# Prologue rebalanced: two more weight-magnitude sums and half of the first delta·u product moved to the Vector engine

A Trainium2 kernel in raw Bass, reviewed for correctness before it was run.

## The reference

~~~python
import numpy as np
import jax
import jax.numpy as jnp
def _softmax(x, axis=-1):
    return jax.nn.softmax(x, axis=axis)
def _gelu(x):
    return jax.nn.gelu(x, approximate=True)
def _silu(x):
    return jax.nn.silu(x)
def _sigmoid(x):
    return jax.nn.sigmoid(x)
def _layernorm(x, axis=-1, eps=1e-05):
    m = jnp.mean(x, axis=axis, keepdims=True)
    v = jnp.var(x, axis=axis, keepdims=True)
    return (x - m) / jnp.sqrt(v + eps)
def _scatter_add(tgt, idx, src, axis=0):
    return tgt.at[idx].add(src)
def _segment_sum(src, seg, n):
    return jax.ops.segment_sum(src, seg, n)
kernel_name = 'mk_seq_preln_d1_jaxref_r4_ad0c8f'
def setup_inputs(seed: int=0):
    np.random.seed(seed)
    _w = jnp.asarray
    def _L0_attn_setup():
        import jax, jax.numpy as jnp
        import numpy as np
        DT_RANK = 64
        D_STATE = 16
        def _selective_scan(u, delta, A, Bm, Cm):
            deltaA = jnp.exp(delta[..., None] * A[None, None])
            deltaB_u = delta[..., None] * Bm[:, :, None, :] * u[..., None]
            def step(h, inp):
                dA, dBu, c = inp
                h = dA * h + dBu
                y = jnp.einsum('bdn,bn->bd', h, c)
                return (h, y)
            b, l, d = u.shape
            h0 = jnp.zeros((b, d, A.shape[1]), dtype=u.dtype)
            xs = (jnp.moveaxis(deltaA, 1, 0), jnp.moveaxis(deltaB_u, 1, 0), jnp.moveaxis(Cm, 1, 0))
            _, ys = jax.lax.scan(step, h0, xs)
            return jnp.moveaxis(ys, 0, 1)
        key = jax.random.key(seed)
        ks = jax.random.split(key, 6)
        B, L, Di = (2, 512, 512)
        x = jax.random.normal(ks[0], (B, L, Di), dtype=jnp.float32)
        W_xproj = jax.random.normal(ks[1], (DT_RANK + 2 * D_STATE, Di), dtype=jnp.float32) * Di ** (-0.5)
        W_dt = jax.random.uniform(ks[2], (Di, DT_RANK), dtype=jnp.float32, minval=-DT_RANK ** (-0.5), maxval=DT_RANK ** (-0.5))
        dt = jnp.exp(jax.random.uniform(ks[3], (Di,), dtype=jnp.float32) * (np.log(0.1) - np.log(0.001)) + np.log(0.001))
        b_dt = dt + jnp.log(-jnp.expm1(-dt))
        A_log = jnp.log(jnp.broadcast_to(jnp.arange(1, D_STATE + 1, dtype=jnp.float32), (Di, D_STATE)))
        D_param = jnp.ones((Di,), dtype=jnp.float32)
        return {'x': x, 'W_xproj': W_xproj, 'W_dt': W_dt, 'b_dt': b_dt, 'A_log': A_log, 'D_param': D_param}
    _L0_attn_in = _L0_attn_setup()
    def _L0_ffn_setup():
        import jax, jax.numpy as jnp
        import numpy as np
        EPS = 1e-06
        Q_B = 128.0
        def layer_norm(x):
            mean = jnp.mean(x, axis=-1, keepdims=True)
            var = jnp.var(x, axis=-1, keepdims=True)
            return (x - mean) / jnp.sqrt(var + EPS)
        def absmax_quant(x):
            gamma = jnp.max(jnp.abs(x), axis=-1, keepdims=True)
            x_hat = jnp.clip(x * Q_B / gamma, -Q_B + EPS, Q_B - EPS)
            return x_hat * gamma / Q_B
        def ternarize_weights(w):
            gamma = jnp.mean(jnp.abs(w))
            return jnp.sign(jnp.round(w / (gamma + EPS))) * gamma
        def bitlinear(x, w):
            xn = layer_norm(x)
            x_hat = xn + jax.lax.stop_gradient(absmax_quant(xn) - xn)
            w_hat = w + jax.lax.stop_gradient(ternarize_weights(w) - w)
            return jnp.einsum('bsd,od->bso', x_hat, w_hat)
        key = jax.random.key(seed)
        k1, k2, k3 = jax.random.split(key, 3)
        B, S, D = (4, 512, 512)
        x = jax.random.normal(k1, (B, S, D), dtype=jnp.float32)
        w_fc = jax.random.normal(k2, (4 * D, D), dtype=jnp.float32) / np.sqrt(D)
        w_proj = jax.random.normal(k3, (D, 4 * D), dtype=jnp.float32) / np.sqrt(4 * D)
        return {'x': x, 'w_fc': w_fc, 'w_proj': w_proj}
    _L0_ffn_in = _L0_ffn_setup()
    _d = {'L0_attn_x': _L0_attn_in['x'], 'L0_attn_W_xproj': _L0_attn_in['W_xproj'], 'L0_attn_W_dt': _L0_attn_in['W_dt'], 'L0_attn_b_dt': _L0_attn_in['b_dt'], 'L0_attn_A_log': _L0_attn_in['A_log'], 'L0_attn_D_param': _L0_attn_in['D_param'], 'L0_ffn_w_fc': _L0_ffn_in['w_fc'], 'L0_ffn_w_proj': _L0_ffn_in['w_proj']}
    _x0 = _d['L0_attn_x']
    _d['L0_attn_x'] = jax.random.normal(jax.random.fold_in(jax.random.key(seed), 1), (4, 1024, 512), dtype=_x0.dtype)
    del _x0
    return _d
def reference(L0_attn_x, L0_attn_W_xproj, L0_attn_W_dt, L0_attn_b_dt, L0_attn_A_log, L0_attn_D_param, L0_ffn_w_fc, L0_ffn_w_proj):
    def _L0_attn_ref(x, W_xproj, W_dt, b_dt, A_log, D_param):
        import jax, jax.numpy as jnp
        import numpy as np
        DT_RANK = 64
        D_STATE = 16
        def _selective_scan(u, delta, A, Bm, Cm):
            deltaA = jnp.exp(delta[..., None] * A[None, None])
            deltaB_u = delta[..., None] * Bm[:, :, None, :] * u[..., None]
            def step(h, inp):
                dA, dBu, c = inp
                h = dA * h + dBu
                y = jnp.einsum('bdn,bn->bd', h, c)
                return (h, y)
            b, l, d = u.shape
            h0 = jnp.zeros((b, d, A.shape[1]), dtype=u.dtype)
            xs = (jnp.moveaxis(deltaA, 1, 0), jnp.moveaxis(deltaB_u, 1, 0), jnp.moveaxis(Cm, 1, 0))
            _, ys = jax.lax.scan(step, h0, xs)
            return jnp.moveaxis(ys, 0, 1)
        x_dbl = jnp.einsum('bld,ed->ble', x, W_xproj)
        dlt = x_dbl[..., :DT_RANK]
        Bm = x_dbl[..., DT_RANK:DT_RANK + D_STATE]
        Cm = x_dbl[..., DT_RANK + D_STATE:]
        delta = jax.nn.softplus(jnp.einsum('blr,dr->bld', dlt, W_dt) + b_dt)
        A = -jnp.exp(A_log.astype(jnp.float32))
        y = _selective_scan(x, delta, A, Bm, Cm)
        return y + x * D_param[None, None, :]
    def _L0_ffn_ref(x, w_fc, w_proj):
        import jax, jax.numpy as jnp
        import numpy as np
        EPS = 1e-06
        Q_B = 128.0
        def layer_norm(x):
            mean = jnp.mean(x, axis=-1, keepdims=True)
            var = jnp.var(x, axis=-1, keepdims=True)
            return (x - mean) / jnp.sqrt(var + EPS)
        def absmax_quant(x):
            gamma = jnp.max(jnp.abs(x), axis=-1, keepdims=True)
            x_hat = jnp.clip(x * Q_B / gamma, -Q_B + EPS, Q_B - EPS)
            return x_hat * gamma / Q_B
        def ternarize_weights(w):
            gamma = jnp.mean(jnp.abs(w))
            return jnp.sign(jnp.round(w / (gamma + EPS))) * gamma
        def bitlinear(x, w):
            xn = layer_norm(x)
            x_hat = xn + jax.lax.stop_gradient(absmax_quant(xn) - xn)
            w_hat = w + jax.lax.stop_gradient(ternarize_weights(w) - w)
            return jnp.einsum('bsd,od->bso', x_hat, w_hat)
        h = bitlinear(x, w_fc)
        h = jax.nn.gelu(h, approximate=False)
        return bitlinear(h, w_proj)
    x = L0_attn_x
    x = x + _L0_attn_ref(_layernorm(x, axis=-1), L0_attn_W_xproj, L0_attn_W_dt, L0_attn_b_dt, L0_attn_A_log, L0_attn_D_param)
    x = x + _L0_ffn_ref(_layernorm(x, axis=-1), L0_ffn_w_fc, L0_ffn_w_proj)
    return x
_drawn_inputs = setup_inputs
def setup_inputs(seed=0):
    import zlib
    import numpy as np
    out = dict(_drawn_inputs(seed))
    spreads = {'L0_attn_D_param': (1.0, 0.2)}
    factors = {}
    for name, (base, spread) in spreads.items():
        noise = np.random.default_rng([zlib.crc32(name.encode()), seed]).standard_normal(out[name].shape)
        drawn = base * np.exp(spread * noise) if base else spread * noise
        out[name] = jnp.asarray(drawn.astype(out[name].dtype))
    for name, factor in factors.items():
        out[name] = (out[name] * factor).astype(out[name].dtype)
    return out
~~~

## The kernel before

This version passed the check below.

Parts that the change does not touch are left out, as marked.

~~~python
from contextlib import ExitStack
import concourse.bass as bass
from concourse import mybir
ALU = mybir.AluOpType
ACT = mybir.ActivationFunctionType
AX = mybir.AxisListType
F32 = mybir.dt.float32
F16 = mybir.dt.float16
P = 128
LN_EPS = 1e-5
BIT_EPS = 1e-6
QB = 128.0
def build(nc, x, wx_t, wdt_t, b_dt, a_log, d_param, w_pieces, out):
    B, L, D = x.shape
    NS = a_log.shape[2]
    R = wdt_t.shape[0]
    ONE = R + 2 * NS
    WP, _, F = w_pieces.shape
    ND = D // P
    CH = 512
    NT = CH // P
    HALVES = L // CH
    STEPS = NS * ND
    FC = F // P
    NB = F // 512
    TILES = B * L // P
    XRING = 4
    BS = 3
    CG = 4
    BEHIND = 3
    LAG = 5
    DVE_ADD, DVE_STATS, DVE_U, DVE_W, DVE_LN, DVE_SKIP = 3, [0, 1, 2, 4], 8, 12, 43, 53
    SOFT_AT = [31, 32, 33, 33, 34, 35, 37, 38, 39, 39, 40, 41] + [DVE_LN + k for k in range(4)]
    POOL_RSTD, POOL_DU = 6, 46
    PE_SKIP, PE_U, PE_DC, PE_B, PE_Z, PE_DU = 3, [10, 12, 14, 16], [16, 18, 20, 22], 26, [27, 29, 34, 36], [51, 53, 54, 55]
    ACT_LN = 45
    xc = x.rearrange("b l d -> (b l) d").rearrange("(c a p) d -> p c a d", p=P, a=NT)
    oc = out.rearrange("b l d -> (b l) d").rearrange("(i p) d -> p i d", p=P)
    x1_dram = nc.dram_tensor("x1_dram", (B * L, D), F32).ap()
    x1c = x1_dram.rearrange("(c a p) d -> p c a d", p=P, a=NT)
    x1i = x1_dram.rearrange("(i p) d -> p i d", p=P)
    c_dram = nc.dram_tensor("c_dram", (B * HALVES, NS, CH), F32).ap()
    with ExitStack() as ctx:
        def sb(name, shape, dt=F32):
            return ctx.enter_context(nc.sbuf_tensor(name, shape, dt))
        def ps(name, shape, dt=F32):
            return ctx.enter_context(nc.psum_tensor(name, shape, dt))
        def sem(name):
            return ctx.enter_context(nc.semaphore(name))
        ident = sb("ident", [P, P])
        ones = sb("ones", [P, P])
        wx = sb("wx", [P, ND, ONE])
        wdt = sb("wdt", [P, D])
        dpar = sb("dpar", [P, ND])
        neg_a = sb("neg_a", [P, ND, NS])
        w = sb("w", [P, WP, F], F16)
        wsum = sb("wsum", [P, WP])
        gam = sb("gam", [P, 2])
        thr = sb("thr", [P, WP])
        nthr = sb("nthr", [P, WP])
        mhalf = sb("mhalf", [P, 4])
        ln_eps = sb("ln_eps", [P, 4])
# ... lines 63 to 67 left out
        xb = sb("xb", [P, NT, D])
        s1 = sb("s1", [P, NT * D])
        xt = s1[:, :].rearrange("p (i d) -> p i d", i=XRING)
        raw = sb("raw", [P, F])
        ut = sb("ut", [P, ND, CH])
        delta = sb("delta", [P, 2, ND, CH])
        dut = sb("dut", [P, 2, NT, D])
        s2 = [dut[:, k].rearrange("p a d -> p (a d)") for k in range(2)]
        dc = sb("dc", [P, CH])
        bt = sb("bt", [P, 2, NT, NS])
        bs = sb("bs", [P, BS, NT, D])
        da = sb("da", [P, 4, CH])
        hh = sb("hh", [P, 4, CH])
        pp = sb("pp", [P, 4, CH])
        hst = sb("hst", [P, STEPS])
        st6 = sb("st6", [P, NT, 6])
        mv = sb("mv", [P, NT, 2])
        rs = sb("rs", [P, NT])
        cb = sb("cb", [P, CG, NS // CG * CH])
        y = ps("y", [P, NT, 512])
        dbu = ps("dbu", [P, 2, 512])
# ... lines 89 to 91 left out
        xb_in = sem("xb_in")
        sum_in = [sem(f"sum_in{k}") for k in range(WP)]
        raw_in = sem("raw_in")
        const_ready = sem("const_ready")
        id_ready = sem("id_ready")
        prep = sem("prep")
        abs_done = [sem(f"abs_done{k}") for k in range(2)]
        gam_psum = sem("gam_psum")
        gam_ready = sem("gam_ready")
# ... lines 101 to 109 left out
        c_stored = sem("c_stored")
        cb_in = [sem(f"cb_in{k}") for k in range(CG)]
        absz_ready = sem("absz_ready")
        ud_ready = sem("ud_ready")
        e_ready = sem("e_ready")
        l_ready = sem("l_ready")
        dchain = sem("dchain")
        du_ready = sem("du_ready")
        skip_done = sem("skip_done")
        bs_ready = sem("bs_ready")
# ... lines 120 to 128 left out
        AUXN = 14
        AUXF = 10
        BTR0, SCAN0, PROD0, RTR0, AUX0 = 8, 4, 4, 4, 2
        assert HALVES == 2
        LAST = B * HALVES - 1
        def is_first(c):
            return isinstance(c, int) and c == 0
        def has_next(c):
# ... lines 137 to 140 left out
        def chunks(eng, chunk):
            chunk(0, 0, 0)
            with eng.Fori(0, B - 1) as b:
                chunk(b * HALVES + 1, 1, b)
                chunk(b * HALVES + 2, 0, b + 1)
            chunk(LAST, 1, B - 1)
        with nc.Block() as block:
            @block.sync
            def _(sp):
                sp.dma_start(xa[:, :, :], xc[:, 0]).then_inc(xa_in, 16)
                sp.dma_start(wx[:, :, :], wx_t.rearrange("(a p) e -> p a e", p=P)).then_inc(w_in, 16)
                sp.dma_start(dpar[:, :], d_param).then_inc(w_in, 16)
                sp.dma_start(neg_a[:, :, :], a_log).then_inc(w_in, 16)
                sp.wait_ge(id_ready, 4)
                sp.dma_start(wdt[0:R, :], wdt_t).then_inc(w_in, 16)
                sp.dma_start(wdt[ONE:ONE + 1, :], b_dt).then_inc(w_in, 16)
                for k in range(WP):
                    if k >= CG:
                        sp.wait_ge(abs_done[0], k - CG + 1)
                    sp.dma_start(cb[:, k % CG, :], w_pieces[k]).then_inc(sum_in[k], 16)
                sp.dma_start(xb[:, :, :], xc[:, 0]).then_inc(xb_in, 16)
                sp.wait_ge(u_ready, 1)
                sp.dma_start(xa[:, :, :], xc[:, 1]).then_inc(xa_in, 16)
                def store_c(c):
                    sp.wait_ge(aux_free, c * AUXF + (AUX0 + 5))
                    sp.dma_start(c_dram[bass.ds(c, 1)].rearrange("o n t -> (o n) t"), dc[R:R + NS, :]).then_inc(c_stored, 16)
                    sp.wait_ge(c_stored, c * 16 + 16)
                def spread_c(c, g):
                    rows = c_dram[bass.ds(c, 1), g * (NS // CG):(g + 1) * (NS // CG), :]
                    sp.dma_start(cb[:, g, :], rows.rearrange("o n t -> (o n t)").partition_broadcast(P)).then_inc(cb_in[g], 16)
                store_c(0)
                sp.wait_ge(abs_done[1], WP - CG)
                for g in range(CG):
                    spread_c(0, g)
                def batch(b, more):
                    for h in range(HALVES):
                        c = b * HALVES + h
                        nxt = h + 1 < HALVES or more
                        sp.wait_ge(tern_done, c * NT + NT)
                        sp.dma_start(raw[:, :], w_pieces[bass.ds(c, 1)].rearrange("o p f -> (o p) f")).then_inc(raw_in, 16)
                        if more:
                            sp.wait_ge(u_ready, c + 2)
                            sp.dma_start(xa[:, :, :], xc[:, bass.ds(c + 2, 1)]).then_inc(xa_in, 16)
                        if nxt:
                            store_c(c + 1)
                            for g in range(CG):
                                sp.wait_ge(prod_done, c * STEPS + (PROD0 + (g + 1) * STEPS // CG))
                                spread_c(c + 1, g)
                        if not has_next(c):
                            sp.wait_ge(aux_full, B * HALVES * AUXN)
                            for i in range(XRING):
                                sp.dma_start(xt[:, i:i + 1], x1i[:, i:i + 1]).then_inc(xt_in[i], 16)
                        sp.wait_ge(x1_added, c * NT + 2 * NT)
                        sp.dma_start(x1c[:, bass.ds(c, 1)], xb[:, :, :]).then_inc(x1_out, 16)
                        if nxt:
                            sp.wait_ge(x1_out, c * 16 + 16)
                            sp.dma_start(xb[:, :, :], xc[:, bass.ds(c + 1, 1)]).then_inc(xb_in, 16)
                with sp.Fori(0, B - 1) as b:
                    batch(b, True)
                batch(B - 1, False)
            @block.gpsimd
            def _(pool):
                nc.gpsimd.memset(ident[:, :], 0.0).then_inc(id_ready, 1)
                nc.gpsimd.memset(ones[:, :], 1.0).then_inc(id_ready, 1)
                nc.gpsimd.memset(dc[:, :], 1.0).then_inc(id_ready, 1)
                nc.gpsimd.memset(wdt[:, :], 0.0).then_inc(id_ready, 1)
                nc.gpsimd.memset(mhalf[:, :], -0.5).then_inc(const_ready, 1)
                nc.gpsimd.memset(ln_eps[:, :], LN_EPS).then_inc(const_ready, 1)
                nc.gpsimd.memset(bit_eps[:, :], BIT_EPS).then_inc(const_ready, 1)
                nc.gpsimd.memset(inv_f[:, :], 1.0 / F).then_inc(const_ready, 1)
                pool.wait_ge(id_ready, 4)
                nc.gpsimd.affine_select(out=ident[:, :], in_=ident[:, :], compare_op=ALU.not_equal, fill=1.0,
                                        base=0, pattern=[[-1, P]], channel_multiplier=1).then_inc(id_ready, 1)
                pool.wait_ge(const_ready, 4)
                def rstd(c):
                    pool.wait_ge(mv_ready, c + 1)
                    nc.gpsimd.tensor_tensor(rs[:, :], mv[:, :, 1], ln_eps[:, :], ALU.add).then_inc(ve_ready, 1)
                    pool.wait_ge(ve_ready, c + 1)
                    nc.gpsimd.tensor_tensor(rs[:, :], rs[:, :], mhalf[:, :], ALU.pow).then_inc(rs_ready, 1)
                def du(c, h, a):
                    pool.wait_ge(dchain, c * 16 + (13 + a))
                    nc.gpsimd.tensor_tensor(s1[:, a * CH:(a + 1) * CH], delta[:, h, a], ut[:, a], ALU.mult).then_inc(du_ready, 1)
                rstd(0)
                for a in range(ND):
                    du(0, 0, a)
                pool.sem_inc(prod_done, PROD0)
                def chunk(c, h, b):
                    nxt = has_next(c)
                    for s in range(STEPS):
                        if nxt and s == POOL_RSTD:
                            rstd(c + 1)
                        if nxt and POOL_DU <= s < POOL_DU + ND:
                            du(c + 1, 1 - h, s - POOL_DU)
                        n = s // ND
                        per = NS // CG
                        if s % (ND * per) == 0:
                            pool.wait_ge(cb_in[n // per], c * 16 + 16)
                        pool.wait_ge(scan_done, c * STEPS + (SCAN0 + s + 1))
                        pool.wait_ge(rtr_done, c * STEPS + (s + 1))
                        nc.gpsimd.tensor_tensor(pp[:, s % 4], hh[:, s % 4], cb[:, n // per, n % per * CH:(n % per + 1) * CH],
                                                ALU.mult).then_inc(prod_done, 1)
                chunks(pool, chunk)
            @block.scalar
            def _(act):
                def magnitudes(k):
                    act.wait_ge(sum_in[k], 16)
                    nc.scalar.activation(w[:, k], cb[:, k % CG, :], ACT.Abs, accum_out=wsum[:, k:k + 1]).then_inc(abs_done[1], 1)
                def evac_ut(c, a):
                    act.wait_ge(skip_done, c + 1)
                    act.wait_ge(aux_full, c * AUXN + (a + 1))
                    nc.scalar.activation(ut[:, a], aux[:, a % 2], ACT.Copy).then_inc(aux_free, 1)
                def evac_dc(c):
                    act.wait_ge(aux_full, c * AUXN + 5)
                    if not isinstance(c, int) or c > 0:
                        act.wait_ge(c_stored, c * 16)
                    nc.scalar.activation(dc[0:ONE, :], aux[0:ONE, 0], ACT.Copy).then_inc(aux_free, 1)
                def evac_bt(c, h):
                    act.wait_ge(aux_full, c * AUXN + 6)
                    nc.scalar.activation(bt[:, h], aux[:, 1].rearrange("p (a n) -> p a n", a=NT)[:, :, R + NS:ONE],
                                         ACT.Copy).then_inc(aux_free, 1)
                def abs_z(c, h, a):
                    act.wait_ge(aux_full, c * AUXN + (7 + a))
                    nc.scalar.activation(s2[h][:, a * CH:(a + 1) * CH], aux[:, a % 2], ACT.Abs).then_inc(absz_ready, 1)
                def exp_z(c, h, a):
                    act.wait_ge(absz_ready, c * ND + (a + 1))
                    nc.scalar.activation(s1[:, a * CH:(a + 1) * CH], s2[h][:, a * CH:(a + 1) * CH], ACT.Exp,
                                         scale=-1.0).then_inc(e_ready, 1)
                def log_z(c):
                    act.wait_ge(dchain, c * 16 + 11)
                    nc.scalar.activation(s1[:, :], s1[:, :], ACT.Ln, bias=1.0).then_inc(l_ready, 1)
                def scale_b(h, n, t):
                    i = nc.scalar.activation(bs[:, (n + h) % BS, t], dut[:, h, t], ACT.Copy, scale=bt[:, h, t, n:n + 1])
                    if t == NT - 1:
                        i.then_inc(bs_ready, 1)
                def evac_dut(c, h, t):
                    act.wait_ge(aux_full, c * AUXN + (11 + t))
                    nc.scalar.activation(dut[:, h, t], aux[:, t % 2], ACT.Copy).then_inc(aux_free, 1)
                act.sem_inc(aux_free, AUX0)
                for a in range(ND):
                    evac_ut(0, a)
                evac_dc(0)
                evac_bt(0, 0)
                for a in range(ND):
                    abs_z(0, 0, a)
                    exp_z(0, 0, a)
                log_z(0)
                act.wait_ge(w_in, 5 * 16)
                nc.scalar.activation(neg_a[:, :, :], neg_a[:, :, :], ACT.Exp).then_inc(prep, 1)
                for k in range(CG, WP):
                    magnitudes(k)
                for t in range(NT):
                    evac_dut(0, 0, t)
                act.wait_ge(aux_free, AUX0 + AUXF)
                for t in range(NT):
                    scale_b(0, 0, t)
                def chunk(c, h, b):
                    nxt = has_next(c)
                    for s in range(STEPS):
                        n, a = divmod(s, ND)
                        if nxt:
                            k = s - LAG
                            if k in PE_U:
                                evac_ut(c + 1, PE_U.index(k))
                            if k == PE_DC[-1]:
                                evac_dc(c + 1)
                            if k == PE_B:
                                evac_bt(c + 1, 1 - h)
                            if k in PE_Z:
                                abs_z(c + 1, 1 - h, PE_Z.index(k))
                            if k - 1 in PE_Z:
                                exp_z(c + 1, 1 - h, PE_Z.index(k - 1))
                            if s == ACT_LN:
                                log_z(c + 1)
                            if k in PE_DU:
                                evac_dut(c + 1, 1 - h, PE_DU.index(k))
                        act.wait_ge(scan_done, c * STEPS + (s + 1))
                        nc.scalar.activation(da[:, s % 4], delta[:, h, a], ACT.Exp,
                                             scale=neg_a[:, a, n:n + 1]).then_inc(exp_ready, 1)
                        if n + 1 < NS:
                            if a == 0:
                                act.wait_ge(btr_done, c * STEPS + (s + BTR0 - (0 if s == 0 and h == 0 else 4)))
                            scale_b(h, n + 1, a)
                        elif nxt:
# ... lines 324 to 330 left out
            def _(pe):
# ... lines 332 to 335 left out
                def make_ut(c, a):
                    pe.wait_ge(u_ready, c + 1)
                    pe.wait_ge(aux_free, c * AUXF + (a + 1))
                    for t in range(NT):
                        i = nc.tensor.transpose(aux[:, a % 2, t * P:(t + 1) * P],
                                                s1[:, t * D + a * P:t * D + (a + 1) * P], ident[:, :])
                    i.then_inc(aux_full, 1)
                def make_dc(c, a):
                    if a == 0:
                        pe.wait_ge(aux_free, c * AUXF + (AUX0 + 3))
                    if a == ND - 1:
                        pe.wait_ge(aux_free, c * AUXF + (AUX0 + 4))
                    i = nc.tensor.matmul(aux[0:ONE, 0], wx[:, a], ut[:, a], start=(a == 0), stop=(a == ND - 1))
                    if a == ND - 1:
                        i.then_inc(aux_full, 1)
                def make_bt(c):
                    pe.wait_ge(aux_free, c * AUXF + (AUX0 + 5))
                    for t in range(NT):
                        i = nc.tensor.transpose(aux[:, 1, t * P:(t + 1) * P], dc[:, t * P:(t + 1) * P], ident[:, :])
                    i.then_inc(aux_full, 1)
                def make_z(c, a):
                    if a < 2:
                        pe.wait_ge(aux_free, c * AUXF + (AUX0 + 5 + a))
                    else:
                        pe.wait_ge(dchain, c * 16 + 3 * (a - 1))
                    nc.tensor.matmul(aux[:, a % 2], wdt[:, a * P:(a + 1) * P], dc[:, :],
                                     start=True, stop=True).then_inc(aux_full, 1)
                def make_dut(c, t):
                    pe.wait_ge(du_ready, c * ND + ND)
                    if t >= 2:
                        pe.wait_ge(aux_free, c * AUXF + (AUX0 + 5 + t))
                    for a in range(ND):
                        i = nc.tensor.transpose(aux[:, t % 2, a * P:(a + 1) * P],
                                                s1[:, a * CH + t * P:a * CH + (t + 1) * P], ident[:, :])
                    i.then_inc(aux_full, 1)
                for a in range(ND):
                    make_ut(0, a)
                pe.wait_ge(w_in, 5 * 16)
                for a in range(ND):
                    make_dc(0, a)
                make_bt(0)
                for a in range(ND):
                    make_z(0, a)
                for t in range(NT):
                    make_dut(0, t)
                pe.wait_ge(abs_done[0], CG)
                pe.wait_ge(abs_done[1], WP - CG)
                nc.tensor.matmul(y[:, 0, 0:WP], ones[:, :], wsum[:, :], start=True, stop=True).then_inc(gam_psum, 1)
                pe.wait_ge(prep, 2)
                pe.wait_ge(gam_ready, 1)
                def chunk(c, h, b):
                    nxt = has_next(c)
                    def spread_b(s):
                        n, a = divmod(s, ND)
                        pe.wait_ge(bs_ready, c * NS + (n + 1))
                        pe.wait_ge(scan_done, c * STEPS + (SCAN0 + s - 1))
                        for t in range(NT):
                            i = nc.tensor.transpose(dbu[:, s % 2, t * P:(t + 1) * P],
                                                    bs[:, (n + h) % BS, t, a * P:(a + 1) * P], ident[:, :])
                        i.then_inc(btr_done, 1)
                    def skip():
                        pe.wait_ge(ud_ready, c * ND + ND)
                        for t in range(NT):
                            pe.wait_ge(x1_added, c * NT + (t + 1))
                            for a in range(ND):
                                i = nc.tensor.matmul(y[:, t, a * P:(a + 1) * P], ut[:, a, t * P:(t + 1) * P],
                                                     ident[:, :], is_transpose=True, start=(a == 0), stop=False,
                                                     skip_group_check=True)
                        i.then_inc(skip_done, 1)
                    def gather(c, s):
                        n, a = divmod(s, ND)
                        pe.wait_ge(prod_done, c * STEPS + (PROD0 + s + 1))
                        for t in range(NT):
                            i = nc.tensor.matmul(y[:, t, a * P:(a + 1) * P], pp[:, s % 4, t * P:(t + 1) * P],
                                                 ident[:, :], is_transpose=True, start=False,
                                                 stop=(s == STEPS - 1), skip_group_check=True)
                        i.then_inc(rtr_done, 1)
                    for s in range(STEPS):
# ... lines 414 to 416 left out
                        if s >= BEHIND:
                            gather(c, s - BEHIND)
                        elif not is_first(c):
                            gather(c - 1, s - BEHIND + STEPS)
                        if nxt:
# ... lines 422 to 436 left out
            def _(dve):
# ... lines 438 to 447 left out
                        i = nc.vector.bn_aggr(mv[:, t], st6[:, t])
                    i.then_inc(mv_ready, 1)
                def normalise(c, t):
                    if t == 0:
                        dve.wait_ge(rs_ready, c + 1)
                        if not isinstance(c, int) or c > 0:
                            dve.wait_ge(aux_full, c * AUXN)
                    i = nc.vector.tensor_scalar(s1[:, t * D:(t + 1) * D], xa[:, t], mv[:, t, 0:1], rs[:, t:t + 1],
                                                ALU.subtract, ALU.mult)
                    if t == NT - 1:
                        i.then_inc(u_ready, 1)
                def softplus(c, h, k):
                    a, op = divmod(k, 3) if k < 3 * ND else (k - 3 * ND, 3)
                    z = delta[:, h, a]
                    e = s1[:, a * CH:(a + 1) * CH]
                    r = s2[h][:, a * CH:(a + 1) * CH]
                    if op == 0:
                        dve.wait_ge(e_ready, c * ND + (a + 1))
                        i = nc.vector.tensor_scalar(r, e, 1.0, 1.0, ALU.add, ALU.subtract)
                    if op == 1:
                        dve.wait_ge(dchain, c * 16 + (3 * a + 1))
                        i = nc.vector.tensor_tensor(r, e, r, ALU.subtract)
                    if op == 2:
                        dve.wait_ge(dchain, c * 16 + (3 * a + 2))
                        i = nc.vector.scalar_tensor_tensor(z, aux[:, a % 2], 0.0, r, ALU.max, ALU.add)
                    if op == 3:
                        dve.wait_ge(dchain, c * 16 + (3 * a + 3))
                        dve.wait_ge(l_ready, c + 1)
                        i = nc.vector.tensor_tensor(z, z, e, ALU.add)
                    i.then_inc(dchain, 1)
                def scale_u(c, a):
                    dve.wait_ge(du_ready, c * ND + (a + 1))
                    nc.vector.tensor_scalar(ut[:, a], ut[:, a], dpar[:, a:a + 1], None, ALU.mult).then_inc(ud_ready, 1)
                def add_x(c):
                    dve.wait_ge(xb_in, c * 16 + 16)
                    dve.wait_ge(rtr_done, c * STEPS + (RTR0 + STEPS))
                    for t in range(NT):
                        nc.vector.tensor_tensor(xb[:, t], y[:, t], xb[:, t], ALU.add).then_inc(x1_added, 1)
                def ternarise(c, k):
                    q, second = divmod(k, 2)
                    if k == 0:
                        dve.wait_ge(raw_in, c * 16 + 16)
                    r = raw[:, q * CH:(q + 1) * CH]
                    o = w[:, bass.ds(c, 1), q * CH:(q + 1) * CH].rearrange("p o f -> p (o f)")
                    if not second:
                        nc.vector.tensor_scalar(o, r, nthr[:, bass.ds(c, 1)], None, ALU.is_lt).then_inc(below_done, 1)
                    else:
                        dve.wait_ge(below_done, c * NT + (q + 1))
                        nc.vector.scalar_tensor_tensor(o, r, thr[:, bass.ds(c, 1)], o, ALU.is_gt,
                                                       ALU.subtract).then_inc(tern_done, 1)
                for t in range(NT):
                    stats(0, t)
                aggregate(0)
                for t in range(NT):
                    normalise(0, t)
                for k in range(CG):
                    dve.wait_ge(sum_in[k], 16)
                    nc.vector.tensor_reduce(wsum[:, k:k + 1], cb[:, k], AX.X, ALU.add,
                                            apply_absolute_value=True).then_inc(abs_done[0], 1)
                for k in range(16):
                    softplus(0, 0, k)
                dve.wait_ge(prep, 1)
                nc.vector.tensor_scalar(neg_a[:, :, :], neg_a[:, :, :], -1.0, None, ALU.mult).then_inc(prep, 1)
                for a in range(ND):
                    scale_u(0, a)
                dve.wait_ge(gam_psum, 1)
                nc.vector.tensor_reduce(gsum[:, :], y[:, 0, 0:WP].rearrange("p (k q) -> p k q", k=2), AX.X,
                                        ALU.add).then_inc(gam_ready, 1)
                dve.wait_ge(gam_ready, 1)
                nc.vector.tensor_scalar(gam[:, :], gsum[:, :], 1.0 / (D * F), None, ALU.mult).then_inc(gam_ready, 1)
                dve.wait_ge(gam_ready, 2)
                for k in range(WP):
                    i = nc.vector.tensor_scalar(thr[:, k:k + 1], gam[:, k // CG:k // CG + 1], BIT_EPS, 0.5, ALU.add, ALU.mult)
                i.then_inc(gam_ready, 1)
                dve.wait_ge(gam_ready, 3)
                nc.vector.tensor_scalar(nthr[:, :], thr[:, :], -1.0, None, ALU.mult).then_inc(gam_ready, 1)
                dve.wait_ge(gam_ready, 4)
                dve.sem_inc(scan_done, SCAN0)
                dve.sem_inc(x1_added, NT)
                dve.sem_inc(tern_done, NT)
                def chunk(c, h, b):
                    nxt = has_next(c)
                    if h > 0:
                        dve.wait_ge(state_saved, b * NS + NS)
                    for s in range(STEPS):
                        n, a = divmod(s, ND)
                        if s == DVE_ADD and not is_first(c):
                            add_x(c - 1)
                        if nxt:
                            if s in DVE_STATS:
                                stats(c + 1, DVE_STATS.index(s))
                            if s == DVE_STATS[-1] + 1:
                                aggregate(c + 1)
# ... lines 541 to 555 left out
                        nc.vector.tensor_tensor_scan(hh[:, s % 4], da[:, s % 4], dbu[:, s % 2],
                                                     hst[:, s:s + 1] if h > 0 else 0.0,
                                                     ALU.mult, ALU.add).then_inc(scan_done, 1)
                        if h + 1 < HALVES and a == ND - 1:
                            dve.wait_ge(scan_done, c * STEPS + (SCAN0 + s + 1))
                            nc.vector.tensor_copy(hst[:, n * ND:(n + 1) * ND], hh[:, :, CH - 1]).then_inc(state_saved, 1)
                chunks(dve, chunk)
                add_x(LAST)
        cf = cb[:, :, :].rearrange("p g f -> p (g f)")
        hb = cf[:, 0:2 * F].rearrange("p (r f) -> p r f", r=2)
        hi = cf[:, 2 * F:3 * F].bitcast(F16).rearrange("p (r f) -> p r f", r=2)
# ... lines 567 to 572 left out
        w1 = w[:, 0:ND, :]
        w2 = w[:, ND:WP, :].rearrange("p g (q d) -> p (g q) d", q=4)
        tiny = sb("tiny", [P, 4, 24])
        xst6 = sb("xst6", [P, 6])
# ... lines 577 to 597 left out
        HT = FC // 4
        TPT = 1 + HT
        G = 4
        AHEAD = 3
        RES0 = 2
        XMEAN, XVAR, XA, XK, XMAX = range(5)
        HSUM, HNEG, HSQ, HA, HK, HMAX = 5, 9, 10, 11, 12, 13
        RX, QX, SX, RH, SH = 14, 15, 16, 17, 18
        def missed(i):
            return max(0, i - (TILES - AHEAD)) if isinstance(i, int) else 0
        def t_of_x(i):
            return i if isinstance(i, int) and i < AHEAD else (i - AHEAD) * TPT + (AHEAD + HT)
        def t_of_h(i, k):
            return i * TPT + (AHEAD + k - missed(i))
# ... lines 612 to 615 left out
        with nc.Block() as block:
# ... lines 617 to 634 left out
            def _(pool):
# ... lines 636 to 640 left out
                def scale_x(i, j, base, n):
                    count[0] = n
                    var, r, q = (tiny[:, j, k:k + 1] for k in (XVAR, RX, QX))
                    pool.wait_ge(xmax_ready, i + 1)
                    link(nc.gpsimd.tensor_tensor(r, var, ln_eps[:, 0:1], ALU.add), base)
                    link(nc.gpsimd.tensor_tensor(r, r, mhalf[:, 0:1], ALU.pow), base)
                    link(nc.gpsimd.tensor_tensor(q, r, r, ALU.mult), base)
                    link(nc.gpsimd.tensor_tensor(q, q, var, ALU.mult), base)
                    link(nc.gpsimd.tensor_tensor(q, q, bit_eps[:, :], ALU.add), base)
                    link(nc.gpsimd.tensor_tensor(q, q, mhalf[:, 0:1], ALU.pow), base)
                    link(nc.gpsimd.tensor_tensor(r, r, q, ALU.mult), base)
                    link(nc.gpsimd.tensor_tensor(r, r, tiny[:, j, XA:XA + 1], ALU.mult), base)
                    nc.gpsimd.tensor_tensor(tiny[:, j, SX:SX + 1], r, gam[:, 0:1], ALU.mult).then_inc(sx_ready, 1)
                    return count[0]
                def scale_h(i, j, base, n):
# ... lines 656 to 658 left out
                    pool.wait_ge(squared, i + 1)
                    link(nc.gpsimd.tensor_tensor(r, tiny[:, j, HSQ:HSQ + 1], inv_f[:, :], ALU.mult), base)
                    link(nc.gpsimd.tensor_tensor(r, r, bit_eps[:, :], ALU.add), base)
                    link(nc.gpsimd.tensor_tensor(r, r, mhalf[:, 0:1], ALU.pow), base)
                    link(nc.gpsimd.tensor_tensor(r, r, tiny[:, j, HA:HA + 1], ALU.mult), base)
                    nc.gpsimd.tensor_tensor(tiny[:, j, SH:SH + 1], r, gam[:, 1:2], ALU.mult).then_inc(sh_ready, 1)
                    return count[0]
                n = 0
# ... lines 667 to 805 left out
            def _(dve):
# ... lines 807 to 813 left out
                def quantise_x(i, j, base, n, freed):
# ... lines 815 to 822 left out
                    link(nc.vector.tensor_scalar(q, xt[:, j], t[:, XMEAN:XMEAN + 1], None, ALU.subtract), base)
                    link(nc.vector.tensor_reduce(t[:, XMAX:XMAX + 1], q, AX.X, ALU.max, apply_absolute_value=True), base)
                    nc.vector.tensor_scalar(t[:, XA:XA + 1], t[:, XMAX:XMAX + 1], 1.0 / QB, None,
                                            ALU.mult).then_inc(xmax_ready, 1)
                    dve.wait_ge(xmax_ready, i + 1)
                    link(nc.vector.reciprocal(t[:, XK:XK + 1], t[:, XA:XA + 1]), base)
                    nc.vector.tensor_scalar(q, q, t[:, XK:XK + 1], QB, ALU.mult, ALU.min).then_inc(xq_ready, 1)
                    return count[0]
                def quantise_h(i, j, base, n):
# ... lines 832 to 834 left out
                    dve.wait_ge(centred, i + 1)
                    link(nc.vector.tensor_reduce(t[:, HMAX:HMAX + 1], h, AX.X, ALU.max, apply_absolute_value=True), base)
                    nc.vector.tensor_scalar(t[:, HA:HA + 1], t[:, HMAX:HMAX + 1], 1.0 / QB, None,
                                            ALU.mult).then_inc(hmax_ready, 1)
                    dve.wait_ge(hmax_ready, i + 1)
                    link(nc.vector.reciprocal(t[:, HK:HK + 1], t[:, HA:HA + 1]), base)
                    dve.wait_ge(squared, i + 1)
                    nc.vector.tensor_scalar(h, h, t[:, HK:HK + 1], QB, ALU.mult, ALU.min).then_inc(hq_ready, 1)
                    return count[0]
                def low_part(k, bank, hi_part, lo_part):
# ... lines 845 to 854 left out
                def slot(i, j, left):
# ... lines 856 to 869 left out
                    nc.vector.scalar_tensor_tensor(xt[:, j], ob[:, j % 2], tiny[:, j, SH:SH + 1], xt[:, j],
                                                   ALU.mult, ALU.add).then_inc(res_done, 1)
                groups(dve, slot)
def kernel(L0_attn_x, L0_attn_W_xproj, L0_attn_W_dt, L0_attn_b_dt, L0_attn_A_log, L0_attn_D_param,
# ... lines 874 to 894 left out
    args = [nc.dram_tensor(f"in_{k}", a.shape, mybir.dt.from_np(a.dtype), kind="ExternalInput").ap()
            for k, a in arrays.items()]
    out = nc.dram_tensor("out", arrays["x"].shape, F32, kind="ExternalOutput").ap()
# ... lines 898 to 901 left out
~~~

## The change

The prologue before the first scan chunk is split more evenly over the engines. The Vector engine now sums |w| for `VP = 6` of the eight weight pieces instead of four, which leaves two for the Scalar engine. It also computes the upper two of the four `delta * u` blocks of chunk 0, which GpSimd used to compute alone. The waits on `abs_done` and the first chunk's wait on `du_ready` are adjusted to the new shares, and the steady-state loop keeps its old schedule.

~~~diff
--- before.py
+++ after.py
@@ -26,8 +26,9 @@
     TILES = B * L // P
     XRING = 4
     BS = 3
     CG = 4
+    VP = 6
     BEHIND = 3
     LAG = 5
     DVE_ADD, DVE_STATS, DVE_U, DVE_W, DVE_LN, DVE_SKIP = 3, [0, 1, 2, 4], 8, 12, 43, 53
     SOFT_AT = [31, 32, 33, 33, 34, 35, 37, 38, 39, 39, 40, 41] + [DVE_LN + k for k in range(4)]
@@ -168,9 +169,10 @@
                 def spread_c(c, g):
                     rows = c_dram[bass.ds(c, 1), g * (NS // CG):(g + 1) * (NS // CG), :]
                     sp.dma_start(cb[:, g, :], rows.rearrange("o n t -> (o n t)").partition_broadcast(P)).then_inc(cb_in[g], 16)
                 store_c(0)
-                sp.wait_ge(abs_done[1], WP - CG)
+                sp.wait_ge(abs_done[0], VP)
+                sp.wait_ge(abs_done[1], WP - VP)
                 for g in range(CG):
                     spread_c(0, g)
                 def batch(b, more):
                     for h in range(HALVES):
@@ -220,9 +222,9 @@
                 def du(c, h, a):
                     pool.wait_ge(dchain, c * 16 + (13 + a))
                     nc.gpsimd.tensor_tensor(s1[:, a * CH:(a + 1) * CH], delta[:, h, a], ut[:, a], ALU.mult).then_inc(du_ready, 1)
                 rstd(0)
-                for a in range(ND):
+                for a in range(ND // 2):
                     du(0, 0, a)
                 pool.sem_inc(prod_done, PROD0)
                 def chunk(c, h, b):
                     nxt = has_next(c)
@@ -285,9 +287,9 @@
                     exp_z(0, 0, a)
                 log_z(0)
                 act.wait_ge(w_in, 5 * 16)
                 nc.scalar.activation(neg_a[:, :, :], neg_a[:, :, :], ACT.Exp).then_inc(prep, 1)
-                for k in range(CG, WP):
+                for k in range(VP, WP):
                     magnitudes(k)
                 for t in range(NT):
                     evac_dut(0, 0, t)
                 act.wait_ge(aux_free, AUX0 + AUXF)
@@ -377,10 +379,10 @@
                 for a in range(ND):
                     make_z(0, a)
                 for t in range(NT):
                     make_dut(0, t)
-                pe.wait_ge(abs_done[0], CG)
-                pe.wait_ge(abs_done[1], WP - CG)
+                pe.wait_ge(abs_done[0], VP)
+                pe.wait_ge(abs_done[1], WP - VP)
                 nc.tensor.matmul(y[:, 0, 0:WP], ones[:, :], wsum[:, :], start=True, stop=True).then_inc(gam_psum, 1)
                 pe.wait_ge(prep, 2)
                 pe.wait_ge(gam_ready, 1)
                 def chunk(c, h, b):
@@ -475,9 +477,9 @@
                         dve.wait_ge(l_ready, c + 1)
                         i = nc.vector.tensor_tensor(z, z, e, ALU.add)
                     i.then_inc(dchain, 1)
                 def scale_u(c, a):
-                    dve.wait_ge(du_ready, c * ND + (a + 1))
+                    dve.wait_ge(du_ready, c * ND + (ND if is_first(c) else a + 1))
                     nc.vector.tensor_scalar(ut[:, a], ut[:, a], dpar[:, a:a + 1], None, ALU.mult).then_inc(ud_ready, 1)
                 def add_x(c):
                     dve.wait_ge(xb_in, c * 16 + 16)
                     dve.wait_ge(rtr_done, c * STEPS + (RTR0 + STEPS))
@@ -499,14 +501,17 @@
                     stats(0, t)
                 aggregate(0)
                 for t in range(NT):
                     normalise(0, t)
-                for k in range(CG):
+                for k in range(VP):
                     dve.wait_ge(sum_in[k], 16)
-                    nc.vector.tensor_reduce(wsum[:, k:k + 1], cb[:, k], AX.X, ALU.add,
+                    nc.vector.tensor_reduce(wsum[:, k:k + 1], cb[:, k % CG], AX.X, ALU.add,
                                             apply_absolute_value=True).then_inc(abs_done[0], 1)
                 for k in range(16):
                     softplus(0, 0, k)
+                for a in range(ND // 2, ND):
+                    dve.wait_ge(dchain, 13 + a)
+                    nc.vector.tensor_tensor(s1[:, a * CH:(a + 1) * CH], delta[:, 0, a], ut[:, a], ALU.mult).then_inc(du_ready, 1)
                 dve.wait_ge(prep, 1)
                 nc.vector.tensor_scalar(neg_a[:, :, :], neg_a[:, :, :], -1.0, None, ALU.mult).then_inc(prep, 1)
                 for a in range(ND):
                     scale_u(0, a)
~~~

## The check

The check is the build for the chip, then a run in the instruction-level simulator with its race detector on. The run must end, and the outputs must be finite and agree with the reference within bounds. The ways it can end:

A. it passes
B. a data race: two accesses to the same memory (SBUF, PSUM or DRAM) that nothing orders, a PSUM bank conflict among them
C. a semaphore race: a wait that different increments can meet, or an increment or clear that is not ordered with a wait and can change what the wait sees
D. deadlock or hang: instructions wait on each other for ever, whether the build finds the cycle, the simulator stops, or the run times out
E. NaN or inf turns up in an output or on the way
F. wrong values: finite, but they differ from the reference by more than the check allows
G. a read of memory that was never written or still holds another tile's data, or an access out of bounds
H. the build refuses the kernel: no space, an operand or instruction that the hardware rules do not allow, or a check of the builder such as low-precision accumulation
I. the chip stops the program with an error

## The review, before the run

**Sizes.** `w2 = w[:, ND:WP, :]` with `q=4`, and `batch` indexing pieces by chunk, give WP = 8, F = 2048, ND = NT = CG = 4. A `cb` slot holds 4·512 = 2048 floats, exactly one piece.

**`cb` ring during the sums.** SP loads piece k into `cb[:, k % CG]`. For k = 4..7 it first waits `abs_done[0] >= k - CG + 1`, that is 1..4. Only DVE increments `abs_done[0]`, in order k = 0..5, so values 1..4 still mean slots 0..3 have been read. DVE then reads pieces 4 and 5 from slots 0 and 1 after `sum_in[4]` and `sum_in[5]`. ACT reads pieces 6 and 7 from slots 2 and 3 after `sum_in[6]` and `sum_in[7]`. The index became `cb[:, k % CG]`, so k = 4, 5 stay in bounds.

**`cb` reuse by `spread_c(0, g)`.** SP now waits `abs_done[0] >= 6` and `abs_done[1] >= 2`. Those are the full totals, so all four slots have had their last read.

**`wsum`.** DVE writes columns 0..5 and ACT writes 6..7. PE waits for 6 and 2 before the ones-matmul, so every column is written. `w[:, 4]` and `w[:, 5]` no longer receive the Abs dump. `ternarise` writes each slice with `is_lt` before reading it, as it already did for 0..3.

**`du_ready`, the place that deserves the least trust.** Two engines now increment it without mutual order: Pool twice (a = 0, 1) and DVE twice (a = 2, 3). An intermediate wait would be ambiguous. The first-chunk waiters are `make_dut(0, t)` at `c * ND + ND` = 4 and `scale_u(0, a)`, changed to `ND if is_first(c)` = 4. Both need all four increments.

A fifth increment comes from Pool's `du(1, ...)`, which needs `dchain >= 29`. DVE reaches that only after its own `scale_u(0)` wait on 4. It also needs chunk 1's `make_z`, which PE issues after `make_dut(0)`. So it cannot stand in for a missing one. Later chunks have Pool alone, and 4c+a+1 still counts correctly.

**DVE product operands.**
- `delta[:, 0, a]` is written by softplus op 3, whose increment is number 13+a; `dve.wait_ge(dchain, 13 + a)` covers it. The Trainium skill's "VectorE: DVE Perf Modes" says the pipeline drain does not make a same-engine read-after-write safe, so this explicit wait is needed, and it is present.
- The same wait covers overwriting the `s1` block that op 3 read as `e`. ACT's `log_z` write came earlier through `l_ready`.
- `ut` was written by `evac_ut`. It is ordered through `aux_free`, `make_dc`, `evac_dc`, `make_z` and `e_ready`.
- Pool writes `s1` columns 0..1023 and DVE writes 1024..2047, so they are disjoint.

**In-place `scale_u`.** It overwrites `ut` only after four increments, so both Pool's reads of blocks 0, 1 and DVE's reads of blocks 2, 3 are finished.

**`aux` banks.** `make_dut(0, 0..1)` relies on `du_ready` alone. DVE's last product follows `dchain >= 16`, which is beyond the op 2 reads of both banks. The ACT `abs_z` reads precede them through `e_ready`.

**Deadlock.** DVE's sums 4 and 5 need SP loads released by sums 0 and 1. Softplus needs only ACT and PE work, none of which waits for the sums. `log_z` needs `dchain` 11, then `prep` 1 follows. Pool's two products need `dchain` 13 and 14. ACT's `magnitudes(6..7)` need loads released by sums 2 and 3. ACT then does `evac_dut`, which lets PE finish `make_dut` (`aux_free` 9 and 10) and run the gamma matmul. `aux_free` still reaches 2+4+1+1+4 = 12. No cycle.

**`prod_done`.** Pool's initial +4 may come earlier than before. It only seeds the ring of products; nothing uses it to infer that `du` ended.

**Numerics and legality.** The moved `delta * u` products are fp32 with matching [128, 512] shapes starting at partition 0. Gamma changes at most in summation order, around 1e-7 relative, so a ternary flip is unlikely and would be minor.

Chances: A 89%, B 3%, C 4%, D 1%, E 0.5%, F 1%, G 0.5%, H 0.5%, I 0.5%.

Forecast: A

## The result

The version passed the check.

## Which parts matter

Each of these was run through the same check:

- the change without its part at lines 172 to 172 (from `sp.wait_ge(abs_done[1], WP - CG)`) of the kernel before: deadlocked ("DeadlockException: Deadlock detected! / simulate(): machine quiescent with 25 timeline(s) still parked — deadlock: /   core 0 I-1506: parked on SemWait { wait: SyncWait { sync_type: semaphore, id: 143, ant_name: Some("scan_done"), wait_mode: sem_ge_imm, wait_value: Some(9), wait_reg: None }, receive_overhead_ns: 8 }")
- the change without its part at lines 381 to 382 (from `pe.wait_ge(abs_done[0], CG)`) of the kernel before: deadlocked ("DeadlockException: Deadlock detected! / simulate(): machine quiescent with 32 timeline(s) still parked — deadlock: /   core 0 I-10690: parked on SemWait { wait: SyncWait { sync_type: semaphore, id: 120, ant_name: Some("tern_done"), wait_mode: sem_ge_reg, wait_value: None, wait_reg: Some("SP_tmp_92") }, receive_overhead_ns: 0 }")
- the change without its part at lines 479 to 479 (from `dve.wait_ge(du_ready, c * ND + (a + 1))`) of the kernel before: failed with a semaphore race ("SemaphoreRace: DVE (I-6512) waits for semaphore $138 du_ready >= 1, which can be met by Pool (I-282) (incremented it to 1) and also by DVE (I-6506) (incremented it to 3), DVE (I-6508) (incremented it to 4): on hardware the wait may pass after either.")

## Why

The change moves work between engines, so it holds only if every count that assumed the old shares was moved too. Three parts were taken out one at a time, and each removal failed.

**The `cb` slots before the first C spread.** Two Abs sums moved from ACT to DVE, so `abs_done[0]` ends at 6 and `abs_done[1]` at 2. SP waits for both totals, `sp.wait_ge(abs_done[0], VP)` and `sp.wait_ge(abs_done[1], WP - VP)`, before `spread_c(0, g)` overwrites the slots.

With the old line SP waits for `abs_done[1] >= 4`. ACT increments it only in `magnitudes(6)` and `magnitudes(7)`, both ahead of its first chunk. SP stays there, short of `spread_c(0, 0)`. Pool, at the first step of its first chunk, waits for `cb_in[0] >= 16`, which only that spread gives.

The run without this part deadlocked. The printed timeline is parked on `scan_done` at 9. That fits a downstream stall: the seed of 4 plus four scans is 8, and `hh` has four slots. DVE's own wait for the ring is in left-out lines, so that last link is inferred.

**The gamma matmul.** PE now waits for 6 and 2 before it reads `wsum`. With the old 4 and 4 it never reaches the matmul that increments `gam_psum`. DVE waits on `gam_psum` in its prologue, ahead of `dve.sem_inc(tern_done, NT)`. SP, at the head of `batch`, waits on `tern_done`. The run without this part deadlocked with exactly a `tern_done` wait parked, the first link visible on SP's side.

**`du_ready` with two producers.** In chunk 0 Pool adds two and DVE adds two. Nothing orders the two engines' increments, so a value of 1 or 2 does not say whose products are finished. `scale_u` then scales `ut` in place.

With the old `a + 1`, the waits for a = 0 and 1 could pass on DVE's own two increments. DVE could then overwrite `ut` blocks 0 and 1 while Pool still reads them. The run without this part reported a semaphore race on `du_ready >= 1`, meetable by Pool or by DVE. Waiting for `ND` needs all four increments, whatever their order. `make_dut` already waited for `c * ND + ND`.

Later chunks keep `a + 1`, since `is_first(c)` is false there and Pool is again the only producer. The count starts them at 4. Pool's fifth increment needs `dchain >= 29`, which DVE reaches only after its prologue `scale_u` waits.

**The moved products.** DVE waits `dve.wait_ge(dchain, 13 + a)` before it reads `delta[:, 0, a]`. That is the increment of softplus op 3 for block a. It also orders the overwrite of `s1` block a after op 3's read of it. The two engines' halves of `s1` are disjoint columns.

**The ring index.** `cb[:, k % CG]` sends sums 4 and 5 to slots 0 and 1, where SP loaded those pieces. The old `cb[:, k]` would index past four slots.

**Not settled.** Dropping the `dchain` wait, keeping `cb[:, k]`, dropping only SP's `abs_done[0]` wait, and leaving Pool with all four products were not run. The first part removed covers SP's two waits together, so its deadlock shows the effect of the `abs_done[1]` value, not that of the added `abs_done[0]` wait. No time is shown, so whether the new split is faster is open.

## On a chip

The pass says nothing about speed: the Trainium skill's "SBUF — State Buffer" states that a DVE instruction with two SBUF inputs contends with a GpSimd instruction that reads SBUF, so the two halves of the `delta * ut` product may partly serialise on a chip. The order of the `du_ready` increments may differ there, which the wait for all four tolerates; that rests on the code.

## The review in hindsight

The forecast of a pass was right. The deciding step was the treatment of `du_ready`: "Two engines now increment it without mutual order", followed by the check that both first-chunk waiters ask for all four. The run with the old `a + 1` wait reported exactly that semaphore as a race, so the place named as least trustworthy was the right one.

The totals of 6 and 2 for `abs_done`, checked at both SP and PE, were also decisive. Each of the two runs with the old `abs_done` waits deadlocked.

The review said that an intermediate wait "would be ambiguous" but did not spell out the damage. DVE's own two increments could satisfy the waits for blocks 0 and 1, and `ut` could be scaled under Pool's reads. That is a gap in explanation, not in the verdict.

## What to carry to other kernels

When work moves from one engine to another, list every wait on the semaphores of both and recompute each total: two stale totals here each gave a deadlock, and the printed parked wait named a different semaphore from the stale one. When a semaphore gains a second producer with no order between the two, a wait for a partial count need not say whose work is done: check whether each waiter asks for the full total, and whether a later increment could stand in for a missing one. Check in particular a consumer that is also one of the producers, since its own increments can satisfy its wait.
